# A change to a kernel

A Trainium2 kernel in Tile for eight cores. Each change is traced through the code before it is run; then its result is given, and at the end why.

## The inputs

From the reference program:

~~~python
kernel_name = 'mk_sandwich_d1_jaxref_r4_ffcc90'
~~~

The reference program's inputs, by name, type and shape, before any split over the cores:

~~~text
L0_attn_x: bfloat16 [4, 512, 512]
L0_attn_wq: bfloat16 [2048, 512]
L0_attn_wk: bfloat16 [512, 512]
L0_attn_wv: bfloat16 [512, 512]
L0_attn_wo: bfloat16 [512, 2048]
L0_attn_q_norm_w: bfloat16 [2048]
L0_attn_k_norm_w: bfloat16 [512]
L0_ffn_gate_w: bfloat16 [1408, 512]
L0_ffn_up_w: bfloat16 [1408, 512]
L0_ffn_down_w: bfloat16 [512, 1408]
L0_ffn_gate_s: bfloat16 [1408]
L0_ffn_up_s: bfloat16 [1408]
L0_ffn_down_s: bfloat16 [512]
~~~

## The kernel

This version passes the check below.

~~~python
import numpy as np
import concourse.bass as bass
import concourse.tile as tile
from concourse import mybir
from concourse.kernels.custom_comms.operand import get_peer_info
from concourse.libnrt import ArmIdentity
from concourse.masks import make_identity
BF = mybir.dt.bfloat16
F32 = mybir.dt.float32
ALU = mybir.AluOpType
ACT = mybir.ActivationFunctionType
ENG = mybir.EngineType
AX = mybir.AxisListType
GROUPS = [list(range(8))]
JS = ("core_a", "core_b")
ALL = ("core_a", "core_b", "hbm")
NH = 32
ND = 4
NV = NH - ND
def decay_tables():
    s = np.arange(128)[:, None, None]
    off = np.array([0, 128, 256])[None, :, None]
    slope = (2.0 ** (-0.25 * np.arange(ND, NH)))[None, None, :]
    return np.exp(slope * (s - off - 64.0)).astype(np.float32)
def input_shard_spec():
    return {
        "L0_attn_x": (JS, None, None),
        "L0_attn_wq": (JS, "hbm"),
        "L0_attn_wk": (JS, "hbm"),
        "L0_attn_wv": (JS, "hbm"),
        "L0_attn_wo": ("hbm", JS),
        "L0_ffn_gate_w": (ALL, None),
        "L0_ffn_up_w": (ALL, None),
        "L0_ffn_gate_s": (ALL,),
        "L0_ffn_up_s": (ALL,),
        "L0_ffn_down_w": (ALL, None),
        "L0_ffn_down_s": (ALL,),
    }
def kernel(tc, ins, outs):
    with (
        tc.sbuf_pool(name="const", bufs=1) as cp,
        tc.sbuf_pool(name="work", bufs=4) as wp,
        tc.psum_pool(name="ps", bufs=4) as pp,
        tc.manual_schedule(),
    ):
        body(tc, ins, outs, cp, wp, pp)
def body(tc, ins, outs, cp, wp, pp):
    nc = tc.nc
    out = outs[0]
    X = ins["L0_attn_x"]
    par = nc.sync.partition_id() % 2
    def bank(dtype=F32, cols=512, tag="s"):
        return pp.tile([128, cols], dtype, name="ps" + tag, tag=tag, bufs=4 if tag == "s" else 2)
    ident = cp.tile([128, 128], BF, name="ident")
    make_identity(nc, ident[:])
    ones = cp.tile([128, 128], BF, name="ones")
    nc.vector.memset(ones[:], 1.0)
    junk_in = cp.tile([128, 512], BF, name="junk_in", tag="junk")
    nc.vector.memset(junk_in[:], 0.0)
    mhalf = cp.tile([128, 4], F32, name="mhalf")
    nc.vector.memset(mhalf[:], -0.5)
    blk = cp.tile([128, 2], BF, name="blk")
    nc.vector.memset(blk[:], 0.0)
    for h in range(2):
        nc.vector.memset(blk[64 * h:64 * h + 64, h:h + 1], 1.0)
    wk_n = cp.tile([128, 256], BF, name="wk_n")
    nc.scalar.dma_start(out=wk_n[:], in_=ins["L0_attn_wk"][:, :])
    xs = cp.tile([128, 4, 512], BF, name="xs")
    nc.sync.dma_start(
        out=xs[:, 0:2, :],
        in_=X[0, bass.ds((1 - par) * 128, 256), :].rearrange("(t p) d -> p t d", p=128))
    nc.sync.dma_start(out=xs[:, 2, :], in_=X[0, bass.ds((3 - par) * 128, 128), :])
    nc.sync.dma_start(out=xs[:, 3, :], in_=X[0, bass.ds(par * 128, 128), :])
    wq_n = cp.tile([128, 4, 256], BF, name="wq_n")
    wq_v = ins["L0_attn_wq"].rearrange("(h r d) m -> h d r m", h=2, r=4)
    for h in range(2):
        nc.scalar.dma_start(out=wq_n[64 * h:64 * h + 64], in_=wq_v[h])
    wv_n = cp.tile([128, 256], BF, name="wv_n")
    nc.scalar.dma_start(out=wv_n[:], in_=ins["L0_attn_wv"][:, :])
    ftab = nc.inline_tensor(decay_tables(), name="decays")
    fac = cp.tile([128, 3, NV], F32, name="fac")
    nc.sync.dma_start(out=fac[:], in_=ftab[:, :, :])
    warm = cp.tile([128, 1], F32, name="warm")
    nc.scalar.activation(warm[:], mhalf[:, 0:1], ACT.Exp)
    qn = cp.tile([32, 2, 64], BF, name="qn")
    kn = cp.tile([8, 2, 64], BF, name="kn")
    nc.sync.dma_start(
        out=qn[:], in_=ins["L0_attn_q_norm_w"].rearrange("(h o d) -> h o d", o=1, d=64)
        .to_broadcast([32, 2, 64]))
    nc.sync.dma_start(
        out=kn[:], in_=ins["L0_attn_k_norm_w"].rearrange("(h o d) -> h o d", o=1, d=64)
        .to_broadcast([8, 2, 64]))
    table = nc.inline_tensor(
        np.stack([np.zeros((128, 1)), np.ones((128, 1))]).astype(np.float32), name="parity")
    flag = cp.tile([128, 1], F32, name="flag")
    wo_n = cp.tile([128, 2, 512], BF, name="wo_n")
    gun = [cp.tile([88, 2, 512], BF, name=f"{nm}n") for nm in ("gate", "up")]
    sbc = [cp.tile([128, 176], BF, name=f"{nm}c") for nm in ("gate", "up")]
    dn = cp.tile([64, 1408], BF, name="dn", tag="dn")
    dc = cp.tile([128, 64], BF, name="dc")
    def late_loads(after):
        first = nc.sync.dma_start(
            out=wo_n[:], in_=ins["L0_attn_wo"].rearrange("(t p) c -> p t c", p=128))
        tc.add_manual_dep(
            first.ins, after.ins.name,
            mybir.DependencyInfo(mybir.DependencyClass.Sync, mybir.DependencyReason.DATA),
            reason="loads behind the gather")
        for i, nm in enumerate(("gate", "up")):
            nc.sync.dma_start(
                out=gun[i][:], in_=ins[f"L0_ffn_{nm}_w"].rearrange("(t p) d -> p t d", t=2))
            nc.sync.dma_start(
                out=sbc[i][:],
                in_=ins[f"L0_ffn_{nm}_s"].rearrange("(o p) -> o p", o=1).to_broadcast([128, 176]))
        nc.sync.dma_start(out=dn[:], in_=ins["L0_ffn_down_w"][:, :])
        nc.sync.dma_start(
            out=dc[:], in_=ins["L0_ffn_down_s"].rearrange("(o p) -> o p", o=1).to_broadcast([128, 64]))
        nc.sync.dma_start(
            out=flag[:], in_=table[bass.ds(par, 1), :, :].rearrange("a p o -> (a p) o"))
    sk = cp.tile([128, 256], BF, name="sk")
    sq = cp.tile([128, 1024], BF, name="sq")
    sv = cp.tile([128, 256], BF, name="sv")
    so = cp.tile([128, 1024], BF, name="so")
    sgu = cp.tile([128, 8, 176], BF, name="sgu")
    sd = cp.tile([128, 704], BF, name="sd")
    gk = cp.tile([128, 8, 256], BF, name="gk", tag="gk")
    gq = cp.tile([128, 8, 1024], BF, name="gq", tag="gq")
    gv = cp.tile([128, 8, 256], BF, name="gv", tag="gv")
    go = cp.tile([128, 8, 1024], BF, name="go")
    ggu = cp.tile([128, 8, 8, 176], BF, name="ggu")
    gd = cp.tile([128, 8, 704], BF, name="gd")
    st1 = cp.tile([128, 4, 6], F32, name="st1")
    mv1 = cp.tile([128, 4, 2], F32, name="mv1")
    sm1 = cp.tile([128, 1], F32, name="sm1")
    nm1 = cp.tile([128, 4], F32, name="nm1")
    hT = cp.tile([128, 4, 512], BF, name="hT")
    rs1 = cp.tile([128, 4], F32, name="rs1")
    ev1 = cp.tile([128, 4], F32, name="ev1")
    kraw = cp.tile([128, 4, 512], BF, name="kraw", tag="D")
    kT = cp.tile([128, 4, 512], BF, name="kT")
    ksq = cp.tile([128, 4, 512], BF, name="ksq", tag="C")
    rk = cp.tile([128, 4], F32, name="rk")
    V = [cp.tile([128, 8, 65], BF, name=f"V{i}") for i in range(5)]
    for i in range(4):
        nc.gpsimd.memset(V[i][:, :, 64:65], 1.0)
    dist = cp.tile([128, 3, 128], F32, name="dist")
    nc.gpsimd.iota(dist[:], [[128, 3], [1, 128]], base=0, channel_multiplier=-1,
                   allow_small_or_imprecise_dtypes=True)
    nc.gpsimd.affine_select(out=dist[:], in_=dist[:], pattern=[[128, 3], [1, 128]], base=0,
                            channel_multiplier=-1, compare_op=ALU.is_ge, fill=1.0e6)
    nc.gpsimd.affine_select(out=dist[:], in_=dist[:], pattern=[[-128, 3], [-1, 128]], base=256,
                            channel_multiplier=1, compare_op=ALU.is_ge, fill=1.0e6)
    dec = cp.tile([128, 3, ND, 128], BF, name="dec")
    frep = cp.tile([128, 3, NV, 65], BF, name="frep", tag="frep")
    wcol = cp.tile([128, 4, 4], F32, name="wcol")
    knt = cp.tile([128, 8], F32, name="knt")
    pieces = [(gk, sk), (gq, sq), (gv, sv), (go, so), (ggu, sgu), (gd, sd)]
    with tc.collective(
        replica_groups=GROUPS, shared_outs=[g[:] for g, _ in pieces], sems=len(pieces)
    ) as cc:
        def gather(n):
            g, src = pieces[n]
            cc.remote_dma_broadcast_einops(
                g[:], src[:], remote_sem=cc.sems[n],
                repeat="R p k f -> S p k R f" if g is ggu else "R p f -> S p R f")
            cc.wait_inc(cc.sems[n], 16, acquire=[g[:]])
        def transposes(blocks, tag="s"):
            pt = bank(BF, 1024, tag=tag)
            for o, src in blocks:
                p, n = src.shape[0], src.shape[1]
                nc.tensor.transpose(pt[0:n, o:o + p], src, ident[0:p, 0:p])
            return pt
        def spread_factors(u, q):
            sl = slice(7 * q, 7 * q + 7)
            nc.gpsimd.tensor_copy(frep[:, u, sl], fac[:, u, sl].unsqueeze(2).to_broadcast([128, 7, 65]))
        pt = transposes([(128 * k, wk_n[:, 128 * k:128 * k + 128]) for k in range(2)])
        nc.vector.tensor_copy(sk[:], pt[:, 0:256])
        gather(0)
        for k in range(2):
            pt = transposes([(128 * r, wq_n[:, r, 128 * k:128 * k + 128]) for r in range(4)])
            if k == 0:
                nc.vector.tensor_copy(sq[:, 0:512], pt[:, 0:512])
            else:
                nc.scalar.copy(sq[:, 512:1024], pt[:, 0:512])
        gather(1)
        svp = transposes([(128 * k, wv_n[:, 128 * k:128 * k + 128]) for k in range(2)], tag="f")
        for q in range(4):
            spread_factors(2, q)
        hn = [wp.tile([128, 512], BF, name="hn", bufs=4) for _ in range(4)]
        def bn(i):
            nc.vector.bn_stats(st1[:, i, :], xs[:, i, :])
        def ag(i):
            nc.vector.bn_aggr(mv1[:, i, :], st1[:, i, :])
        def neg(i):
            nc.vector.tensor_scalar(nm1[:, i:i + 1], mv1[:, i, 0:1], -1.0, None, op0=ALU.mult)
        def centre(i):
            nc.scalar.activation(hn[i][:], xs[:, i, :], ACT.Identity, bias=nm1[:, i:i + 1])
        def flip(i):
            pt = transposes([(128 * k, hn[i][:, 128 * k:128 * k + 128]) for k in range(4)])
            nc.vector.tensor_copy(hT[:, :, 128 * i:128 * i + 128],
                                  pt[:, 0:512].rearrange("p (k t) -> p k t", k=4))
        junk = bank(tag="O")
        def heat(n):
            for _ in range(n):
                nc.tensor.matmul(junk[:], lhsT=ones[:], rhs=junk_in[:], start=True, stop=True)
        heat(5)
        bn(0)
        bn(1)
        ag(0)
        neg(0)
        bn(2)
        ag(1)
        neg(1)
        ag(2)
        nc.scalar.activation(hn[3][:], xs[:, 3, :], ACT.Copy, accum_out=sm1[:])
        centre(0)
        nc.vector.tensor_scalar(hn[2][:], xs[:, 2, :], mv1[:, 2, 0:1], None, op0=ALU.subtract)
        nc.vector.tensor_scalar(nm1[:, 3:4], sm1[:], 1.0 / 512, None, op0=ALU.mult)
        nc.vector.tensor_scalar(hn[3][:], xs[:, 3, :], nm1[:, 3:4], None, op0=ALU.subtract)
        centre(1)
        flip(0)
        heat(1)
        flip(2)
        flip(3)
        flip(1)
        late_loads(nc.scalar.copy(sv[:], svp[:, 0:256]))
        gather(2)
        bn(3)
        ag(3)
        nc.vector.tensor_scalar(rs1[:], mv1[:, :, 1], 1e-5, None, op0=ALU.add)
        nc.vector.tensor_scalar(ev1[:], rs1[:], 1e-6, None, op0=ALU.mult)
        for q in range(4):
            spread_factors(1, q)
        nc.gpsimd.tensor_tensor(rs1[:], rs1[:], mhalf[:], op=ALU.pow)
        for j in range(4):
            ps = bank()
            for kt in range(4):
                nc.tensor.matmul(
                    ps[:], lhsT=gk[:, 2 * j + kt // 2, 128 * (kt % 2):128 * (kt % 2) + 128],
                    rhs=hT[:, kt, :], start=kt == 0, stop=kt == 3)
            nc.scalar.activation(ksq[:, j, :], ps[:], ACT.Square)
            nc.vector.tensor_copy(kraw[:, j, :], ps[:])
        def rsqrt(dst, scale, eps):
            nc.vector.scalar_tensor_tensor(dst, dst, scale, eps, op0=ALU.mult, op1=ALU.add)
            nc.gpsimd.tensor_tensor(dst, dst, mhalf[:, 0:dst.shape[1]], op=ALU.pow)
        def k_sums():
            hk = bank(tag="O")
            for t in range(4):
                for j in range(4):
                    c = (t * 4 + j) * 2
                    nc.tensor.matmul(hk[:, c:c + 2], lhsT=ksq[:, j, 128 * t:128 * t + 128],
                                     rhs=blk[:], start=True, stop=True)
            nc.vector.reduce_sum(rk[:], hk[:, 0:32].rearrange("p (t c) -> p t c", t=4), axis=AX.X)
            rsqrt(rk[:], 1.0 / 512, ev1[:])
        pt = bank(BF, 1024, tag="O")
        nc.tensor.transpose(pt[:, 0:32], qn[:].rearrange("h i d -> h (i d)"), ident[0:32, 0:32])
        nc.tensor.transpose(pt[:, 32:40], kn[:].rearrange("h i d -> h (i d)"), ident[0:8, 0:8])
        nc.vector.tensor_scalar(knt[:], pt[:, 32:40], 0.125, None, op0=ALU.mult)
        for h in range(2):
            sl = slice(64 * h, 64 * h + 64)
            qv = pt[sl, 0:32].rearrange("p (j h r) -> p j h r", j=4, h=2)[:, :, h, :]
            kv = knt[sl].rearrange("p (j h) -> p j h", h=2)[:, :, h:h + 1].to_broadcast([64, 4, 4])
            nc.vector.tensor_tensor(wcol[sl], qv, kv, op=ALU.mult)
        qT = [[None] * 4 for _ in range(2)]
        qsq, qw, rqs, hss = [None] * 2, [None] * 2, [None] * 2, [None] * 2
        for qt in range(2):
            qsq[qt] = [cp.tile([128, 512], BF, name=f"qsq{qt}{j}", tag=f"qsq{j}") for j in range(4)]
            qw[qt] = [cp.tile([128, 512], BF, name=f"qw{qt}{j}", tag=f"qw{j}") for j in range(4)]
        qps = {}
        def q_mm(qt, j, r0, r1, tag="f"):
            if r0 == 0:
                qps[qt, j] = bank(tag=tag)
            ps = qps[qt, j]
            for r in range(r0, r1):
                for kt in range(4):
                    o = ((kt % 2) * 4 + r) * 128
                    nc.tensor.matmul(
                        ps[:, 128 * r:128 * r + 128], lhsT=gq[:, 2 * j + kt // 2, o:o + 128],
                        rhs=hT[:, kt, 256 + 128 * qt:384 + 128 * qt], start=kt == 0, stop=kt == 3)
        def q_evac(qt, j):
            ps = qps[qt, j]
            nc.scalar.activation(qsq[qt][j][:], ps[:], ACT.Square)
            nc.vector.tensor_tensor(
                qw[qt][j][:].rearrange("p (r t) -> p r t", r=4), ps[:].rearrange("p (r t) -> p r t", r=4),
                wcol[:, j, :].unsqueeze(2).to_broadcast([128, 4, 128]), op=ALU.mult)
        def q_sums(qt, tag):
            hs = bank(tag=tag)
            for j in range(4):
                for r in range(4):
                    c = (4 * j + r) * 2
                    nc.tensor.matmul(hs[:, c:c + 2], lhsT=qsq[qt][j][:, 128 * r:128 * r + 128],
                                     rhs=blk[:], start=True, stop=True)
            rq = cp.tile([128, 1], F32, name=f"rq{qt}")
            nc.vector.reduce_sum(rq[:], hs[:, 0:32], axis=AX.X)
            rsqrt(rq[:], 1.0 / 2048, ev1[:, 2 + qt:3 + qt])
            rqs[qt] = rq
        def spread(cols, nm, tag, copy):
            n = len(cols)
            dg = cp.tile([128, n, 128], BF, name=f"dg{nm}", tag=f"dg{n}")
            for t, c in enumerate(cols):
                nc.vector.tensor_scalar(dg[:, t, :], ident[:], c, None, op0=ALU.mult)
            sp = bank(tag=tag)
            nc.tensor.matmul(sp[:, 0:128 * n], lhsT=ones[:], rhs=dg[:].rearrange("p t c -> p (t c)"),
                             start=True, stop=True)
            b = cp.tile([128, n, 128], BF, name=f"sp{nm}", tag=f"sp{n}")
            copy(b[:].rearrange("p t c -> p (t c)"), sp[:, 0:128 * n])
            return b
        def q_scale(qt, tag, beside=lambda: None):
            rqb = spread([rqs[qt][:]], f"q{qt}", tag, nc.vector.tensor_copy)
            beside()
            for j in range(4):
                t = cp.tile([128, 512], BF, name=f"qT{qt}{j}")
                nc.vector.tensor_tensor(
                    t[:].rearrange("p (r t) -> p r t", r=4),
                    qw[qt][j][:].rearrange("p (r t) -> p r t", r=4),
                    rqb[:].to_broadcast([128, 4, 128]), op=ALU.mult)
                qT[qt][j] = t
        gv_v = gv[:].rearrange("p (j x) f -> p j x f", x=2)
        vps = {}
        def v_mm(i, k0, k1, tag="f"):
            if k0 == 0:
                vps[i] = bank(tag=tag)
            for kt in range(k0, k1):
                nc.tensor.matmul(
                    vps[i][:], lhsT=hT[:, kt, 128 * i:128 * i + 128],
                    rhs=gv_v[:, :, kt // 2, 128 * (kt % 2):128 * (kt % 2) + 128],
                    start=kt == 0, stop=kt == 3)
        def v_evac(i):
            nc.scalar.activation(V[i][:, :, 0:64], vps[i][:].rearrange("p (g d) -> p g d", g=8),
                                 ACT.Copy, scale=rs1[:, i:i + 1])
        vd = {}
        for slot, u in ((0, 2), (1, 1), (2, 0), (3, 0), (4, 1)):
            vd[slot] = cp.tile([128, NV, 65], BF, name=f"vd{slot}")
        def v_decay(slot, u, j):
            g0, g1 = max(2 * j, ND // 4), 2 * j + 2
            sl = slice(4 * g0 - ND, 4 * g1 - ND)
            eng = nc.gpsimd if u == 1 else nc.vector
            eng.tensor_tensor(
                vd[slot][:, sl].rearrange("p (g r) d -> p g r d", r=4),
                V[slot][:, g0:g1, :].unsqueeze(2).to_broadcast([128, g1 - g0, 4, 65]),
                frep[:, u, sl].rearrange("p (g r) d -> p g r d", r=4), op=ALU.mult)
        def send_wo(t):
            pt = transposes([(256 * r + 128 * t, wo_n[:, t, 128 * r:128 * r + 128]) for r in range(4)], tag="O")
            nc.scalar.copy(
                so[:].rearrange("p (r t f) -> p r t f", r=4, t=2)[:, :, t, :],
                pt[:, 0:1024].rearrange("p (r t f) -> p r t f", r=4, t=2)[:, :, t, :])
            if t == 1:
                gather(3)
        def send_gu(i):
                pt = transposes([(k * 176 + 88 * t, gun[i][:, t, 128 * k:128 * k + 128])
                                 for t in range(2) for k in range(4)], tag="O")
                pv = pt[:, 0:704].rearrange("p (k f) -> p k f", k=4)
                sb = sbc[i][:].unsqueeze(1).to_broadcast([128, 4, 176])
                if i == 0:
                    nc.vector.tensor_tensor(sgu[:, 0:4, :], pv, sb, op=ALU.mult)
                else:
                    nc.vector.scalar_tensor_tensor(sgu[:, 4:8, :], pv, 0.5, sb, op0=ALU.mult, op1=ALU.mult)
                    gather(4)
        def send_d():
            pt = transposes([(64 * m, dn[:, 128 * m:128 * m + 128]) for m in range(11)], tag="O")
            nc.vector.tensor_tensor(
                sd[:].rearrange("p (m f) -> p m f", m=11), pt[:, 0:704].rearrange("p (m f) -> p m f", m=11),
                dc[:].unsqueeze(1).to_broadcast([128, 11, 64]), op=ALU.mult)
            gather(5)
        def k_scale(j):
            nc.vector.tensor_tensor(kT[:, j, :], kraw[:, j, :], rkb.rearrange("p t c -> p (t c)"), op=ALU.mult)
        def decay_head(h):
            nc.scalar.activation(dec[:, 0:3, h, :], dist[:], ACT.Exp, scale=-(2.0 ** (-0.25 * h)))
        q_mm(0, 0, 0, 4)
        q_evac(0, 0)
        k_sums()
        q_mm(0, 1, 0, 4)
        q_evac(0, 1)
        decay_head(0)
        q_mm(0, 2, 0, 4, "s")
        q_evac(0, 2)
        q_mm(0, 3, 0, 4, "s")
        v_mm(0, 0, 4)
        rkb = spread([rk[:, t:t + 1] for t in range(4)], "k", "O", nc.scalar.copy)[:]
        q_evac(0, 3)
        for q in range(4):
            spread_factors(0, q)
        q_sums(0, "O")
        k_scale(0)
        v_evac(0)
        v_mm(1, 0, 4)
        decay_head(1)
        v_evac(1)
        v_mm(2, 0, 2, "s")
        q_scale(0, "O", lambda: v_mm(2, 2, 4))
        decay_head(2)
        v_evac(2)
        decay_head(3)
        UNITS = (((0, 2), (2, 0), (1, 1)), ((3, 0), (4, 1)))
        a_t = [cp.tile([128, 2048], BF, name=f"a{qt}", tag=("gk", "gv")[qt]) for qt in range(2)]
        aT = [cp.tile([128, 16, 128], BF, name=f"aT{qt}", tag=("aT", "D")[qt]) for qt in range(2)]
        pairs = [(qt, j, n) for qt in range(2) for j in range(4) for n in range(len(UNITS[qt]))]
        sps, probs = {}, {}
        def scores(k):
            qt, j, n = pairs[k]
            slot = UNITS[qt][n][0] % 4
            sps[k] = []
            for h in range(2):
                sl = slice(64 * h, 64 * h + 64)
                ps = bank()
                nc.tensor.matmul(ps[:], lhsT=kT[sl, j, 128 * slot:128 * slot + 128],
                                 rhs=qT[qt][j][sl, :], start=True, stop=True)
                sps[k].append(ps)
        def exps(k):
            qt, j, n = pairs[k]
            u = UNITS[qt][n][1]
            for h in range(2):
                g = 2 * j + h
                p = wp.tile([128, 512], BF, name="p", bufs=12)
                nc.scalar.activation(p[:], sps[k][h][:], ACT.Exp)
                if 4 * g < ND:
                    nc.vector.tensor_tensor(
                        p[:], p[:], dec[:, u, 4 * g:4 * g + 4, :].rearrange("p r t -> p (r t)"), op=ALU.mult)
                elif u in (0, 2):
                    sgn = 1 if u == 0 else -1
                    pv = p[:].rearrange("p (r t) -> p r t", r=4)
                    nc.gpsimd.affine_select(
                        out=pv, in_=pv, pattern=[[0, 4], [sgn, 128]], base=0,
                        channel_multiplier=-sgn, compare_op=ALU.is_ge, fill=0.0)
                probs[qt, j, n, h] = p
        def pv(qt, j):
            for h in range(2):
                g = 2 * j + h
                O = bank(tag="O")
                for r in range(4):
                    for n, (slot, u) in enumerate(UNITS[qt]):
                        head = 4 * g + r
                        rhs = V[slot][:, g, :] if head < ND else vd[slot][:, head - ND, :]
                        nc.tensor.matmul(
                            O[:, 65 * r:65 * r + 65], lhsT=probs[qt, j, n, h][:, 128 * r:128 * r + 128],
                            rhs=rhs, start=n == 0, stop=n == len(UNITS[qt]) - 1)
                Ov = O[:, 0:260].rearrange("p (r c) -> p r c", c=65)
                rc = wp.tile([128, 4, 1], F32, name="rc", bufs=3)
                nc.vector.reciprocal(rc[:], Ov[:, :, 64:65])
                nc.vector.tensor_tensor(
                    a_t[qt][:, 256 * g:256 * g + 256].rearrange("p (r d) -> p r d", r=4),
                    Ov[:, :, 0:64], rc[:].to_broadcast([128, 4, 64]), op=ALU.mult)
        def flip_a(qt, j):
            pt = transposes([(128 * i, a_t[qt][:, 512 * j + 128 * i:512 * j + 128 * i + 128])
                             for i in range(4)], tag="f")
            nc.vector.tensor_copy(aT[qt][:, 4 * j:4 * j + 4, :],
                                  pt[:, 0:512].rearrange("p (i t) -> p i t", i=4))
        go_v = go[:].rearrange("p s (r f) -> p s r f", r=4)
        ggu_v = ggu[:].rearrange("p k s f -> p k (s f)")
        x1 = cp.tile([128, 2, 512], F32, name="x1", tag="C")
        hd = cp.tile([128, 2, 11, 128], BF, name="hd", tag="frep")
        h2T = [cp.tile([128, 4, 128], BF, name=f"h2T{qt}") for qt in range(2)]
        ys = {}
        def norm_stats(src, nm):
            st = cp.tile([128, 6], F32, name=f"st{nm}")
            mv = cp.tile([128, 2], F32, name=f"mv{nm}")
            sc = cp.tile([128, 2], F32, name=f"sc{nm}")
            nc.vector.bn_stats(st[:], src)
            nc.vector.bn_aggr(mv[:], st[:])
            nc.vector.tensor_scalar(sc[:, 1:2], mv[:, 1:2], 1e-5, None, op0=ALU.add)
            nc.gpsimd.tensor_tensor(sc[:, 1:2], sc[:, 1:2], mhalf[:, 0:1], op=ALU.pow)
            return mv, sc
        def centred(src, mv, sc):
            nc.vector.tensor_scalar(sc[:, 0:1], mv[:, 0:1], -1.0, None, op0=ALU.mult)
            t = wp.tile([128, 512], F32, name="t", bufs=2)
            nc.scalar.activation(t[:], src, ACT.Identity, bias=sc[:, 0:1])
            return t
        def scaled_add(dst, t, sc, add):
            nc.vector.scalar_tensor_tensor(dst, t[:], sc[:, 1:2], add, op0=ALU.mult, op1=ALU.add)
        def proj_mm(qt, i0, i1, tag):
            if i0 == 0:
                ys[qt] = bank(tag=tag)
            for i in range(i0, i1):
                nc.tensor.matmul(ys[qt][:], lhsT=aT[qt][:, i, :],
                                 rhs=go_v[:, 2 * (i // 4):2 * (i // 4) + 2, i % 4, :],
                                 start=i == 0, stop=i == 15)
        norm, h2s, dgs = {}, {}, {}
        def proj_stats(qt):
            norm[qt] = norm_stats(ys[qt][:], f"2{qt}")
        def proj_centre(qt):
            norm[qt] = centred(ys[qt][:], *norm[qt]), norm[qt][1]
        def proj_add(qt):
            h2s[qt] = cp.tile([128, 512], BF, name=f"h2{qt}")
            scaled_add(h2s[qt][:], *norm[qt], hn[2 + qt][:])
            norm[qt] = norm_stats(h2s[qt][:], f"3{qt}")
        def proj_diag(qt):
            dgs[qt] = cp.tile([128, 128], BF, name=f"dh{qt}")
            nc.vector.tensor_scalar(dgs[qt][:], ident[:], norm[qt][1][:, 1:2], None, op0=ALU.mult)
        def proj_flip(qt):
            pt = bank()
            for k in range(4):
                nc.tensor.matmul(pt[:, 128 * k:128 * k + 128], lhsT=h2s[qt][:, 128 * k:128 * k + 128],
                                 rhs=dgs[qt][:], start=True, stop=True)
            nc.scalar.copy(h2T[qt][:], pt[:].rearrange("p (k t) -> p k t", k=4))
        def residual(qt):
            nc.scalar.activation(x1[:, qt, :], h2s[qt][:], ACT.Identity, bias=mv1[:, 2 + qt, 0:1])
        gps = {}
        def gate_up_mm(qt, m0, tag="s"):
            n = min(2, 11 - m0)
            ps = gps[qt, m0] = bank(tag=tag)
            for gu in range(2):
                for e in range(n):
                    for k in range(4):
                        o = (2 * gu + e) * 128
                        nc.tensor.matmul(
                            ps[:, o:o + 128],
                            lhsT=ggu_v[:, 4 * gu + k, 128 * (m0 + e):128 * (m0 + e) + 128],
                            rhs=h2T[qt][:, k, :], start=k == 0, stop=k == 3)
        def gate_up_act(qt, m0):
            n = min(2, 11 - m0)
            ps = gps[qt, m0]
            th = wp.tile([128, 256], F32, name="th", bufs=3)
            c = 128 * n
            nc.scalar.activation(th[:, 0:c], ps[:, 0:c], ACT.Tanh, scale=0.5)
            nc.vector.scalar_tensor_tensor(th[:, 0:c], th[:, 0:c], 1.0, ps[:, 0:c],
                                           op0=ALU.add, op1=ALU.mult)
            nc.vector.tensor_tensor(
                hd[:, qt, m0:m0 + n, :].rearrange("p m t -> p (m t)"), th[:, 0:c],
                ps[:, 256:256 + c], op=ALU.mult)
        def gate_up(qt, m0):
            gate_up_mm(qt, m0)
            gate_up_act(qt, m0)
        def down_mm(qt, m0=0, m1=11):
            if m0 == 0:
                ys[qt] = bank(tag="O")
            for m in range(m0, m1):
                nc.tensor.matmul(ys[qt][:], lhsT=hd[:, qt, m, :],
                                 rhs=gd[:, :, 64 * m:64 * m + 64], start=m == 0, stop=m == 10)
        def final_norm(qt):
            mv, sc = norm_stats(ys[qt][:], f"4{qt}")
            t = centred(ys[qt][:], mv, sc)
            scaled_add(gq[:, 0, 512 * qt:512 * qt + 512], t, sc, x1[:, qt, :])
        def v_flag():
            nc.vector.tensor_scalar(V[4][:], V[0][:], flag[:], None, op0=ALU.mult)
        def decays(qt, j):
            return [lambda slot=slot, u=u: v_decay(slot, u, j) for slot, u in UNITS[qt]]
        Q1 = lambda j, h: (lambda: q_mm(1, j, 2 * h, 2 * h + 2))
        vd1 = lambda qt, j, n: (lambda: v_decay(*UNITS[qt][n], j))
        call = lambda f, *a: (lambda: f(*a))
        fill = {
            0: [vd1(0, 0, 2), vd1(0, 0, 0), call(k_scale, 1), vd1(0, 0, 1), Q1(0, 0), Q1(0, 1), call(q_evac, 1, 0)],
            1: [vd1(0, 1, 2), Q1(1, 0), call(send_wo, 0), Q1(1, 1), call(q_evac, 1, 1), vd1(0, 1, 0)],
            2: [call(send_wo, 1), call(k_scale, 2), Q1(2, 0), vd1(0, 1, 1)],
            3: [Q1(2, 1), call(q_evac, 1, 2), vd1(0, 2, 2)],
            4: [call(send_gu, 0), Q1(3, 0), vd1(0, 2, 0)],
            5: [call(send_gu, 1), Q1(3, 1), call(q_evac, 1, 3), call(k_scale, 3)],
            6: [vd1(0, 2, 1), call(v_mm, 3, 0, 2), vd1(0, 3, 2)],
            7: [call(v_mm, 3, 2, 4), call(v_evac, 3), call(q_sums, 1, "f"), vd1(0, 3, 0)],
            8: [vd1(0, 3, 1)],
            9: [v_flag, call(q_scale, 1, "f")],
            10: [vd1(1, 0, 1), vd1(1, 0, 0)],
            11: [call(send_d), vd1(1, 1, 1)],
            12: [vd1(1, 1, 0), call(proj_mm, 0, 0, 4, "f")],
            13: [vd1(1, 2, 1), call(proj_mm, 0, 4, 8, "f")],
            14: [vd1(1, 2, 0), call(proj_mm, 0, 8, 12, "f")],
            15: [vd1(1, 3, 1), call(proj_mm, 0, 12, 16, "f"), call(proj_stats, 0)],
            16: [call(proj_centre, 0), call(proj_add, 0)],
            17: [vd1(1, 3, 0), call(proj_diag, 0)],
            18: [call(proj_flip, 0), call(gate_up_mm, 0, 0), call(gate_up_act, 0, 0)],
            19: [call(gate_up_mm, 0, 2), call(gate_up_act, 0, 2)],
        }
        scores(0)
        done = []
        for k, (qt, j, n) in enumerate(pairs):
            if k + 1 < len(pairs):
                scores(k + 1)
            exps(k)
            for f in fill.get(k, ()):
                f()
            if k > 0 and n == 0:
                pv(*pairs[k - 1][:2])
                done.append(pairs[k - 1][:2])
            elif n == len(UNITS[qt]) - 1 and done:
                flip_a(*done[-1])
        gate_up(0, 4)
        pv(1, 3)
        gate_up(0, 6)
        flip_a(1, 3)
        proj_mm(1, 0, 12, "f")
        gate_up_mm(0, 8)
        proj_mm(1, 12, 16, "f")
        proj_stats(1)
        gate_up_act(0, 8)
        proj_centre(1)
        gate_up_mm(0, 10)
        proj_add(1)
        gate_up_act(0, 10)
        down_mm(0)
        proj_diag(1)
        proj_flip(1)
        residual(0)
        residual(1)
        gate_up(1, 0)
        gate_up(1, 2)
        final_norm(0)
    where = {}
    for n in range(128):
        arm = ArmIdentity(n, n=128)
        where[arm.logical] = arm.pa
    with tc.collective(replica_groups=GROUPS, shared_outs=[gq[:]], sems=2) as cc:
        def finish(qt):
            cols = slice(512 * qt, 512 * qt + 512)
            for arm in tc.SwitchCoreId([ENG.Pool], n=128):
                r = arm.logical % 8
                if r == 0:
                    if qt == 0:
                        cc.wait_entry_barrier(synchronizes=[gq[:]])
                    engines = sum(
                        bin(get_peer_info(where[arm.logical + q], arm.pa).peer_dma_mask).count("1")
                        for q in range(1, 8))
                    cc.wait_inc(cc.sems[qt], engines, acquire=[gq[:, 1:8, cols]])
                else:
                    peer = get_peer_info(arm.pa, where[arm.logical - r])
                    cc.remote_dma(
                        gq[:, r, cols], gq[:, 0, cols], remote_sem=cc.sems[qt], pid=peer.peer_pid,
                        routing_id=peer.peer_routing_id, dma_engine_mask=peer.peer_dma_mask)
            src = gq[:].rearrange("p (j x) f -> p j x f", x=2)
            for x in range(2):
                row = (3 - x) * 128 if qt == 0 else x * 128
                eng = nc.sync if x == 0 or qt == 0 else nc.scalar
                eng.dma_start(out=out[:, row:row + 128, :].rearrange("j p f -> p j f"),
                              in_=src[:, :, x, cols])
        finish(0)
        for m0 in (4, 6, 8, 10):
            gate_up(1, m0)
        down_mm(1)
        final_norm(1)
        finish(1)
~~~

## The check

Each version is built for the chip and then run in the instruction-level simulator with its race detector on. The run must end, and the outputs must be finite and agree with the reference within bounds. A version can fail by a data race, a semaphore race, a deadlock, NaN or inf, wrong values, a read of memory that it has not written, or a refusal by the build. The simulator fills memory that was never written with NaN and refuses most reads of bytes that still belong to an earlier tile. Tile gives a tile its slot at its first write; tiles of one tag take their slots in the order in which the code first writes them, while other ready work may be reordered; a deadlock over slots is found when the kernel is built. The race detector takes semaphore waits and drains, with what follows from them, as order. Queue order serves between TensorE's matmuls and transposes, except in the row-tile case below; on another engine it does not order a compute instruction's write after an earlier compute instruction's read, whatever the distance. It also counts as data races, when nothing orders them, two engines on one PSUM bank and 32-partition quadrant, reads included; two matmuls from different row tiles of one tiling mode into one bank and quadrant; and two Pool instructions in which different Q7 cores both read or both write the same 16 partitions, the cores being counted from each operand's start partition. A wait on an engine's compute instruction covers its earlier compute instructions. Most reads of SBUF or PSUM bytes last written under another tensor's name are refused, padding included.

## Change 1, to the kernel above

~~~diff
--- before.py
+++ after.py
@@ -105,6 +105,8 @@
             first.ins, after.ins.name,
             mybir.DependencyInfo(mybir.DependencyClass.Sync, mybir.DependencyReason.DATA),
             reason="loads behind the gather")
+        nc.sync.dma_start(
+            out=flag[:], in_=table[bass.ds(par, 1), :, :].rearrange("a p o -> (a p) o"))
         for i, nm in enumerate(("gate", "up")):
             nc.sync.dma_start(
                 out=gun[i][:], in_=ins[f"L0_ffn_{nm}_w"].rearrange("(t p) d -> p t d", t=2))
@@ -114,8 +116,6 @@
         nc.sync.dma_start(out=dn[:], in_=ins["L0_ffn_down_w"][:, :])
         nc.sync.dma_start(
             out=dc[:], in_=ins["L0_ffn_down_s"].rearrange("(o p) -> o p", o=1).to_broadcast([128, 64]))
-        nc.sync.dma_start(
-            out=flag[:], in_=table[bass.ds(par, 1), :, :].rearrange("a p o -> (a p) o"))
     sk = cp.tile([128, 256], BF, name="sk")
     sq = cp.tile([128, 1024], BF, name="sq")
     sv = cp.tile([128, 256], BF, name="sv")
@@ -184,7 +184,7 @@
         gather(1)
         svp = transposes([(128 * k, wv_n[:, 128 * k:128 * k + 128]) for k in range(2)], tag="f")
         for q in range(4):
-            spread_factors(2, q)
+            spread_factors(0, q)
         hn = [wp.tile([128, 512], BF, name="hn", bufs=4) for _ in range(4)]
         def bn(i):
             nc.vector.bn_stats(st1[:, i, :], xs[:, i, :])
@@ -365,35 +365,39 @@
             nc.vector.tensor_tensor(kT[:, j, :], kraw[:, j, :], rkb.rearrange("p t c -> p (t c)"), op=ALU.mult)
         def decay_head(h):
             nc.scalar.activation(dec[:, 0:3, h, :], dist[:], ACT.Exp, scale=-(2.0 ** (-0.25 * h)))
-        q_mm(0, 0, 0, 4)
-        q_evac(0, 0)
+        def decay_head(h):
+            nc.scalar.activation(dec[:, 0:3, h, :], dist[:], ACT.Exp, scale=-(2.0 ** (-0.25 * h)))
+        def v_flag():
+            nc.vector.tensor_scalar(V[4][:], V[0][:], flag[:], None, op0=ALU.mult)
+        q_mm(1, 0, 0, 4)
+        q_evac(1, 0)
         k_sums()
-        q_mm(0, 1, 0, 4)
-        q_evac(0, 1)
+        q_mm(1, 1, 0, 4)
+        q_evac(1, 1)
         decay_head(0)
-        q_mm(0, 2, 0, 4, "s")
-        q_evac(0, 2)
-        q_mm(0, 3, 0, 4, "s")
+        q_mm(1, 2, 0, 4, "s")
+        q_evac(1, 2)
+        q_mm(1, 3, 0, 4, "s")
+        v_mm(3, 0, 4)
+        rkb = spread([rk[:, t:t + 1] for t in range(4)], "k", "O", nc.scalar.copy)[:]
+        q_evac(1, 3)
+        for q in range(4):
+            spread_factors(2, q)
         v_mm(0, 0, 4)
-        rkb = spread([rk[:, t:t + 1] for t in range(4)], "k", "O", nc.scalar.copy)[:]
-        q_evac(0, 3)
-        for q in range(4):
-            spread_factors(0, q)
-        q_sums(0, "O")
+        q_sums(1, "O")
         k_scale(0)
+        v_evac(3)
+        decay_head(1)
         v_evac(0)
-        v_mm(1, 0, 4)
-        decay_head(1)
-        v_evac(1)
-        v_mm(2, 0, 2, "s")
-        q_scale(0, "O", lambda: v_mm(2, 2, 4))
+        send_wo(0)
+        q_scale(1, "O", lambda: send_wo(1))
         decay_head(2)
-        v_evac(2)
+        v_flag()
         decay_head(3)
         UNITS = (((0, 2), (2, 0), (1, 1)), ((3, 0), (4, 1)))
-        a_t = [cp.tile([128, 2048], BF, name=f"a{qt}", tag=("gk", "gv")[qt]) for qt in range(2)]
-        aT = [cp.tile([128, 16, 128], BF, name=f"aT{qt}", tag=("aT", "D")[qt]) for qt in range(2)]
-        pairs = [(qt, j, n) for qt in range(2) for j in range(4) for n in range(len(UNITS[qt]))]
+        a_t = [cp.tile([128, 2048], BF, name=f"a{qt}", tag=("gv", "gk")[qt]) for qt in range(2)]
+        aT = [cp.tile([128, 16, 128], BF, name=f"aT{qt}", tag=("D", "aT")[qt]) for qt in range(2)]
+        pairs = [(qt, j, n) for qt in (1, 0) for j in range(4) for n in range(len(UNITS[qt]))]
         sps, probs = {}, {}
         def scores(k):
             qt, j, n = pairs[k]
@@ -516,8 +520,8 @@
             nc.vector.tensor_tensor(
                 hd[:, qt, m0:m0 + n, :].rearrange("p m t -> p (m t)"), th[:, 0:c],
                 ps[:, 256:256 + c], op=ALU.mult)
-        def gate_up(qt, m0):
-            gate_up_mm(qt, m0)
+        def gate_up(qt, m0, tag="s"):
+            gate_up_mm(qt, m0, tag)
             gate_up_act(qt, m0)
         def down_mm(qt, m0=0, m1=11):
             if m0 == 0:
@@ -529,69 +533,59 @@
             mv, sc = norm_stats(ys[qt][:], f"4{qt}")
             t = centred(ys[qt][:], mv, sc)
             scaled_add(gq[:, 0, 512 * qt:512 * qt + 512], t, sc, x1[:, qt, :])
-        def v_flag():
-            nc.vector.tensor_scalar(V[4][:], V[0][:], flag[:], None, op0=ALU.mult)
-        def decays(qt, j):
-            return [lambda slot=slot, u=u: v_decay(slot, u, j) for slot, u in UNITS[qt]]
-        Q1 = lambda j, h: (lambda: q_mm(1, j, 2 * h, 2 * h + 2))
         vd1 = lambda qt, j, n: (lambda: v_decay(*UNITS[qt][n], j))
         call = lambda f, *a: (lambda: f(*a))
         fill = {
-            0: [vd1(0, 0, 2), vd1(0, 0, 0), call(k_scale, 1), vd1(0, 0, 1), Q1(0, 0), Q1(0, 1), call(q_evac, 1, 0)],
-            1: [vd1(0, 1, 2), Q1(1, 0), call(send_wo, 0), Q1(1, 1), call(q_evac, 1, 1), vd1(0, 1, 0)],
-            2: [call(send_wo, 1), call(k_scale, 2), Q1(2, 0), vd1(0, 1, 1)],
-            3: [Q1(2, 1), call(q_evac, 1, 2), vd1(0, 2, 2)],
-            4: [call(send_gu, 0), Q1(3, 0), vd1(0, 2, 0)],
-            5: [call(send_gu, 1), Q1(3, 1), call(q_evac, 1, 3), call(k_scale, 3)],
-            6: [vd1(0, 2, 1), call(v_mm, 3, 0, 2), vd1(0, 3, 2)],
-            7: [call(v_mm, 3, 2, 4), call(v_evac, 3), call(q_sums, 1, "f"), vd1(0, 3, 0)],
-            8: [vd1(0, 3, 1)],
-            9: [v_flag, call(q_scale, 1, "f")],
-            10: [vd1(1, 0, 1), vd1(1, 0, 0)],
-            11: [call(send_d), vd1(1, 1, 1)],
-            12: [vd1(1, 1, 0), call(proj_mm, 0, 0, 4, "f")],
-            13: [vd1(1, 2, 1), call(proj_mm, 0, 4, 8, "f")],
-            14: [vd1(1, 2, 0), call(proj_mm, 0, 8, 12, "f")],
-            15: [vd1(1, 3, 1), call(proj_mm, 0, 12, 16, "f"), call(proj_stats, 0)],
-            16: [call(proj_centre, 0), call(proj_add, 0)],
-            17: [vd1(1, 3, 0), call(proj_diag, 0)],
-            18: [call(proj_flip, 0), call(gate_up_mm, 0, 0), call(gate_up_act, 0, 0)],
-            19: [call(gate_up_mm, 0, 2), call(gate_up_act, 0, 2)],
+            0: [vd1(1, 0, 0), vd1(1, 0, 1), call(q_mm, 0, 0, 0, 4), call(q_evac, 0, 0), call(k_scale, 1)],
+            1: [vd1(1, 1, 1), call(q_mm, 0, 1, 0, 4), call(q_evac, 0, 1), vd1(1, 1, 0)],
+            2: [call(k_scale, 2), call(q_mm, 0, 2, 0, 4), call(pv, 1, 0), call(q_evac, 0, 2)],
+            3: [vd1(1, 2, 1), call(q_mm, 0, 3, 0, 4), call(q_evac, 0, 3), call(flip_a, 1, 0),
+                vd1(1, 2, 0)],
+            4: [call(k_scale, 3), call(v_mm, 1, 0, 4), call(v_evac, 1), call(pv, 1, 1), call(q_sums, 0, "f")],
+            5: [vd1(1, 3, 1), call(v_mm, 2, 0, 4), call(v_evac, 2), call(flip_a, 1, 1),
+                vd1(1, 3, 0)],
+            6: [call(q_scale, 0, "f"), call(pv, 1, 2), call(send_gu, 0)],
+            7: [vd1(0, 0, 2), call(flip_a, 1, 2), call(send_gu, 1)],
+            8: [vd1(0, 0, 0), vd1(0, 0, 1), call(pv, 1, 3), call(proj_mm, 1, 0, 4, "f")],
+            9: [vd1(0, 1, 2), call(proj_mm, 1, 4, 8, "f"), call(flip_a, 1, 3), call(send_d)],
+            10: [vd1(0, 1, 0), call(proj_mm, 1, 8, 12, "f")],
+            11: [call(pv, 0, 0), call(proj_mm, 1, 12, 16, "f"), vd1(0, 1, 1), call(proj_stats, 1)],
+            12: [vd1(0, 2, 2), vd1(0, 2, 1), call(proj_centre, 1)],
+            13: [call(flip_a, 0, 0), call(proj_add, 1)],
+            14: [vd1(0, 2, 0), call(pv, 0, 1), vd1(0, 3, 1), call(proj_diag, 1)],
+            15: [call(proj_flip, 1), vd1(0, 3, 2), vd1(0, 3, 0)],
+            16: [call(gate_up, 1, 0, "f"), call(flip_a, 0, 1)],
+            17: [call(pv, 0, 2), call(gate_up, 1, 2, "f")],
+            18: [call(gate_up, 1, 4, "f"), call(flip_a, 0, 2)],
+            19: [call(gate_up, 1, 6, "f")],
         }
         scores(0)
-        done = []
-        for k, (qt, j, n) in enumerate(pairs):
+        for k in range(len(pairs)):
             if k + 1 < len(pairs):
                 scores(k + 1)
             exps(k)
-            for f in fill.get(k, ()):
+            for f in fill[k]:
                 f()
-            if k > 0 and n == 0:
-                pv(*pairs[k - 1][:2])
-                done.append(pairs[k - 1][:2])
-            elif n == len(UNITS[qt]) - 1 and done:
-                flip_a(*done[-1])
-        gate_up(0, 4)
-        pv(1, 3)
-        gate_up(0, 6)
-        flip_a(1, 3)
-        proj_mm(1, 0, 12, "f")
-        gate_up_mm(0, 8)
-        proj_mm(1, 12, 16, "f")
-        proj_stats(1)
-        gate_up_act(0, 8)
-        proj_centre(1)
-        gate_up_mm(0, 10)
-        proj_add(1)
-        gate_up_act(0, 10)
-        down_mm(0)
-        proj_diag(1)
-        proj_flip(1)
+        pv(0, 3)
+        proj_mm(0, 0, 8, "f")
+        flip_a(0, 3)
+        proj_mm(0, 8, 12, "f")
+        gate_up_mm(1, 8)
+        proj_mm(0, 12, 16, "f")
+        proj_stats(0)
+        gate_up_act(1, 8)
+        proj_centre(0)
+        gate_up_mm(1, 10)
+        proj_add(0)
+        gate_up_act(1, 10)
+        down_mm(1)
+        proj_diag(0)
+        proj_flip(0)
+        residual(1)
         residual(0)
-        residual(1)
-        gate_up(1, 0)
-        gate_up(1, 2)
-        final_norm(0)
+        gate_up(0, 0)
+        gate_up(0, 2)
+        final_norm(1)
     where = {}
     for n in range(128):
         arm = ArmIdentity(n, n=128)
@@ -602,7 +596,7 @@
             for arm in tc.SwitchCoreId([ENG.Pool], n=128):
                 r = arm.logical % 8
                 if r == 0:
-                    if qt == 0:
+                    if qt == 1:
                         cc.wait_entry_barrier(synchronizes=[gq[:]])
                     engines = sum(
                         bin(get_peer_info(where[arm.logical + q], arm.pa).peer_dma_mask).count("1")
@@ -616,12 +610,12 @@
             src = gq[:].rearrange("p (j x) f -> p j x f", x=2)
             for x in range(2):
                 row = (3 - x) * 128 if qt == 0 else x * 128
-                eng = nc.sync if x == 0 or qt == 0 else nc.scalar
+                eng = nc.sync if x == 0 or qt == 1 else nc.scalar
                 eng.dma_start(out=out[:, row:row + 128, :].rearrange("j p f -> p j f"),
                               in_=src[:, :, x, cols])
+        finish(1)
+        for m0 in (4, 6, 8, 10):
+            gate_up(0, m0)
+        down_mm(0)
+        final_norm(0)
         finish(0)
-        for m0 in (4, 6, 8, 10):
-            gate_up(1, m0)
-        down_mm(1)
-        final_norm(1)
-        finish(1)
~~~

### Trace

1. The hunks in order.
 - `late_loads`: the `flag` DMA moves ahead of the gate and up loads on the sync queue.
 - The first factor round changes from `spread_factors(2, q)` to `spread_factors(0, q)`. It touches `frep` and `fac` on Pool.
 - The prelude now handles `qt=1`, V slots 3 and 0, both `send_wo` calls and `v_flag`. It touches tags "f", "s" and "O". `decay_head` is defined twice with one body.
 - The tags of `a_t` and `aT` are swapped: a0→gv, a1→gk, aT0→D, aT1→aT. `pairs` runs qt 1 before qt 0.
 - `gate_up` gains a tag argument.
 - `fill` is rewritten, now with explicit `pv` and `flip_a`. The tail swaps qt.
 - `finish`: the entry barrier moves to qt 1, the store engine choice flips, and the call order is 1 then 0.

2. Flag and factors. `v_flag` reads `flag` and `V[0]`. The DMA is traced inside `late_loads`, before the prelude. `v_evac(0)` and the memset of column 64 also come before `v_flag`, so all 65 columns of `V[4]` come from written bytes. `frep` u=0 is spread first, u=1 after gather 2 and u=2 in the prelude. Fill 0 uses `v_decay(3,0,0)` and `v_decay(4,1,0)`; u=2 is first used at fill 7. Each plane is written before it is read.

3. Python names. Is anything used before it is set? `scores(0)` needs `qT[1]` from `q_scale(1, ...)` and kT row 0 from `k_scale(0)`; both are in the prelude, with `rkb` assigned before `k_scale`. Pairs are k=0..7 for qt 1 (two units per j) and k=8..19 for qt 0 (three units per j). `scores(2)` runs at k=1 and needs `k_scale(1)` (fill 0). `scores(4)` at k=3 needs `k_scale(2)` (fill 2). `scores(6)` at k=5 needs `k_scale(3)` (fill 4). `scores(8)` at k=7 needs `qT[0]`, made at fill 6 after `q_sums(0,"f")` at fill 4 and `q_evac(0,3)` at fill 3. All keys 0..19 exist for `fill[k]`.

4. Probabilities. `pv(1,0)` at fill 2 uses k=0,1; `pv(1,3)` at fill 8 uses k=6,7; `pv(0,0)` at fill 11 uses k=8..10; `pv(0,1)` at 14 uses 11..13; `pv(0,2)` at 17 uses 14..16; `pv(0,3)` after the loop uses 17..19. Twelve `p` buffers hold six pairs, so exps(k) needs buffers of earlier pairs free. exps(6) needs `pv(1,0)` (fill 2), exps(14) needs `pv(0,0)` (fill 11), exps(17) needs `pv(0,1)` (fill 14). Every read is traced first.

5. Decayed values against `pv`. qt 1: j=0 at fill 0, j=1 at 1, j=2 at 3, j=3 at 5; the `pv` calls are at 2, 4, 6, 8. qt 0: j=0 at fills 7 and 8 (pv 11); j=1 at 9, 10, 11, where the last follows `pv(0,0)` and precedes `pv(0,1)` at 14; j=2 at 12 and 14 (pv 17); j=3 at 14 and 15 (pv after the loop). `V[1]` and `V[2]` are evacuated at fills 4 and 5, before fill 7. Nothing is read early.

6. Single-slot tags.
 - gk: `gk` is last read by the K matmuls; `a1` is first written at fill 2.
 - gv: `gv` is last read by `v_mm(2,0,4)` at fill 5; `a0` is first written at fill 11.
 - D: `kraw` is last read by `k_scale(3)` at fill 4; `aT0` is first written by `flip_a(0,0)` at 13.
 - frep: the last reads are the `v_decay` calls of fill 15; `hd` is first written by `gate_up(1,0,"f")` at 16.
 - qsq/qw: the qt-1 tiles are written first and last read by `q_sums(1)` and `q_scale(1)` in the prelude; the qt-0 tiles start at fill 0. The `tile()` calls made qt 0 first, but slots go by first write.
 - C: `ksq` ends at `k_sums`; `x1` begins at `residual(1)`.

7. Tag "f", two banks. In the prelude `v_mm(3)` and `v_mm(0)` are live together, after q 0 and 1 have been evacuated, and both end before fill 0. `ys[1]` opens at fill 8 and is released after `proj_centre(1)` at 12. Between these only `flip_a(1,3)` at fill 9 takes the other bank. Fills 13 to 19 take and release one at a time. After the loop `ys[0]` holds one and `flip_a(0,3)` the other. No third live tile appears.

8. Tag "s", four banks. Does `proj_flip(1)` at fill 15 shift the pairing so that `scores(17)` waits on `exps(16)`, traced later? Live at fill 15 are the two banks of `scores(16)`; those of pair 15 were read by `exps(15)`. The flip takes one and `nc.scalar.copy(h2T...)` frees it. Two are free for `scores(17)` if slots come from a free pool; a strict ring would need the bank of `scores(16)`. The old code settles this: `proj_mm(0,...,"f")` held a bank from k=12 until `proj_centre` at 16 while `flip_a` took "f" at both k=13 and k=15. A strict two-bank ring would have been stuck there, yet that code passes. Free slots are therefore taken, and the question closes.

9. Tag "O". Each `pv` bank, `send_*` bank and `spread` bank is evacuated at once. `q_scale(1,"O", ...)` copies its spread before `send_wo(1)` opens its own. `down_mm(1)` holds one bank until `final_norm(1)`.

10. Projection and FFN order. `proj_mm(1)` slices at 8, 9, 10, 11 need flips 0..3, at fills 3, 5, 7, 9: flip 3 precedes slice 12..16. `proj_mm(0,0,8)` needs flips (0,0) and (0,1) at 13 and 16; 8..12 needs fill 18; 12..16 needs the flip after the loop. stats, centre, add, diag and flip for qt 1 are at 11, 12, 13, 14, 15, then `gate_up` at 16. `hd[:,1]` gets m0 = 0, 2, 4, 6 at 16..19, then 8 and 10 before `down_mm(1)`. `hd[:,0]` gets 0, 2 and then 4..10 before `down_mm(0)`. `ys[1]` is rebound only after `proj_centre(1)`.

11. Gathers. `wo_n` arrives from a DMA that waits on the `sv` copy, so `send_wo` in the prelude has a satisfiable wait. Both halves of `so` are copied before `gather(3)`. The order of gathers 3, 4, 5 stays 3 (prelude), 4 (fill 7), 5 (fill 9), alike on all cores. Pool waits on gather 3 only after sending, and no peer's send needs a later Pool instruction. `go`, `ggu` and `gd` share no tag, so early arrival overwrites nothing.

12. `finish`. The qt-1 call comes first and holds the only `wait_entry_barrier`, before either `wait_inc`. Semaphores remain `cc.sems[qt]`, one increment set each. `final_norm(1)` writes `gq[:,0,512:1024]` before the second collective; `final_norm(0)` writes columns 0..511, disjoint from the transfer in flight. The last gq reads as Q weights are at fill 3, before the collective. Row formulas keep their qt. The stores stay on sync and scalar, both legal DMA issuers, as the Trainium skill's DMA page says.

13. Weighing. The change is a consistent mirror of qt with tags exchanged to match. The riskiest new access is the odd "s" bank of `proj_flip(1)` amid live scores, closed by its immediate `nc.scalar.copy` and the free-pool behaviour shown in step 8. After it comes `hd` over `frep`, closed by the last `v_decay` calls at fill 15. No fault was found; the forecast is that the version passes.

Verdict before the run: it passes the check (chance of passing: 86 in 100).

### Result

The version passed the check.

## Why change 1 passed

A near version deadlocked:

~~~text
concourse.bass_interp.DeadlockException: Deadlock detected!
Tile a1_524 (needed by I-635, InstTensorTensor from kernel.py::443) is waiting for a slot of tag 'gv' of pool 'const' (bufs=1); all of that tag's slots are held by gv_157.
If the tiles on a line above must be live at the same time, raise bufs= for their tag or give some of them another tag.
Core 0, ins I-646, InstReciprocal from kernel.py::442 deadlocked waiting for instruction I-635, InstTensorTensor from kernel.py::443 to start in instruction I-646
Core 0, ins I-647, InstTensorTensor from kernel.py::443 deadlocked waiting for instruction I-646, InstReciprocal from kernel.py::442 to complete in instruction I-647
[cut]
~~~

From that version to this one (the hunks that bear on the fault; one other is left out):

~~~diff
--- before.py
+++ after.py
@@ -396,6 +396,6 @@
         decay_head(3)
         UNITS = (((0, 2), (2, 0), (1, 1)), ((3, 0), (4, 1)))
-        a_t = [cp.tile([128, 2048], BF, name=f"a{qt}", tag=("gk", "gv")[qt]) for qt in range(2)]
-        aT = [cp.tile([128, 16, 128], BF, name=f"aT{qt}", tag=("aT", "D")[qt]) for qt in range(2)]
+        a_t = [cp.tile([128, 2048], BF, name=f"a{qt}", tag=("gv", "gk")[qt]) for qt in range(2)]
+        aT = [cp.tile([128, 16, 128], BF, name=f"aT{qt}", tag=("D", "aT")[qt]) for qt in range(2)]
         pairs = [(qt, j, n) for qt in (1, 0) for j in range(4) for n in range(len(UNITS[qt]))]
         sps, probs = {}, {}
@@ -539,9 +539,9 @@
             0: [vd1(1, 0, 0), vd1(1, 0, 1), call(q_mm, 0, 0, 0, 4), call(q_evac, 0, 0), call(k_scale, 1)],
             1: [vd1(1, 1, 1), call(q_mm, 0, 1, 0, 4), call(q_evac, 0, 1), vd1(1, 1, 0)],
-            2: [call(q_mm, 0, 2, 0, 4), call(pv, 1, 0), call(q_evac, 0, 2)],
-            3: [vd1(1, 2, 1), call(k_scale, 2), call(q_mm, 0, 3, 0, 4), call(q_evac, 0, 3), call(flip_a, 1, 0),
+            2: [call(k_scale, 2), call(q_mm, 0, 2, 0, 4), call(pv, 1, 0), call(q_evac, 0, 2)],
+            3: [vd1(1, 2, 1), call(q_mm, 0, 3, 0, 4), call(q_evac, 0, 3), call(flip_a, 1, 0),
                 vd1(1, 2, 0)],
-            4: [call(v_mm, 1, 0, 4), call(v_evac, 1), call(pv, 1, 1), call(q_sums, 0, "f")],
-            5: [vd1(1, 3, 1), call(k_scale, 3), call(v_mm, 2, 0, 4), call(v_evac, 2), call(flip_a, 1, 1),
+            4: [call(k_scale, 3), call(v_mm, 1, 0, 4), call(v_evac, 1), call(pv, 1, 1), call(q_sums, 0, "f")],
+            5: [vd1(1, 3, 1), call(v_mm, 2, 0, 4), call(v_evac, 2), call(flip_a, 1, 1),
                 vd1(1, 3, 0)],
             6: [call(q_scale, 0, "f"), call(pv, 1, 2), call(send_gu, 0)],
~~~

The rule comes from the check's text and the message: a tile of a one-slot tag takes its slot at its first write, and waits until the earlier tile's last reader has run. The order most easily broken is `gv` against `a1`.

`pv(1, 0)` in fill 2 first writes `a1`, while `gv` is still read by `call(v_mm, 1, 0, 4)` in fill 4 and `call(v_mm, 2, 0, 4)` in fill 5. In the near version `tag=("gk", "gv")[qt]` gave `a1` the tag of `gv`. The message says exactly this: `a1_524`, needed by I-635, waits for tag 'gv', held by `gv_157`. Under `tc.manual_schedule()`, `call(flip_a, 1, 0)` in fill 3 reads `a1` on TensorE ahead of both `v_mm` calls, so the readers that would free `gv` stand behind a reader of `a1`: likely the cycle.

Here `("gv", "gk")` gives `a1` the slot of `gk`, last read by the K matmuls, and `a0` the slot of `gv`, first written by `pv(0, 0)` in fill 11, after fill 5.

`aT` has the same hazard. The near version gave `aT1` tag "D", so `flip_a(1, 0)` in fill 3 would need the slot of `kraw` before `k_scale(3)` in fill 5 (not run). Now `aT0` has "D", first written in fill 13 after `k_scale(3)` in fill 4.

On a chip. No chip run of this version is shown, and a pass in the simulator leaves that open.

The trace in hindsight. The forecast was right. Step 6 decided it: it paired `a1` with `gk` and `a0` with `gv`, and put `v_mm(2,0,4)` at fill 5 before the first write of `a0` at fill 11; its "D" pairing, fill 4 against fill 13, also holds. Step 2 is false in "u=2 is first used at fill 7": `vd1(0, 0, 2)` picks `(1, 1)`, so u is 1, and u=2 is first used by `vd1(0, 0, 0)` in fill 8. Step 11 is loose in "Pool waits on gather 3 only after sending": `cc.wait_inc` only declares the count, and later accesses of `go` wait for it. The pass settles the "s" bank doubt of step 8 for this schedule. Step 13 ranked that doubt above the one-slot tags.

To carry over. When a change reverses the order of two halves that reuse one-slot tags, recheck for each tag that every reader of the old tile is issued before the first write of the new tile, and before any instruction that reads the new tile on the same queue.
